# A change to a kernel

A Trainium2 kernel in raw Bass. Each change is traced through the code before it is run; then its result is given, and at the end why.

## The kernel

This version passes the check below. Parts that the changes do not touch are left out, as marked.

~~~python
from contextlib import ExitStack
import concourse.bass as bass
from concourse import mybir
F32 = mybir.dt.float32
BF16 = mybir.dt.bfloat16
I32 = mybir.dt.int32
ALU = mybir.AluOpType
ACT = mybir.ActivationFunctionType
AX_X = mybir.AxisListType.X
P = 128
BIG = 1.0e30
def gnn_layer(nc, x, src, dst, etype, w_q, w_k, w_v, attn_bias, out_w, out_b, gamma, beta, out):
    N, HID = x.shape
    E = src.shape[0]
    R, H, _, D = w_q.shape
    RH = R * H
    TILES = -(-N // P)
    NPAD = TILES * P
    LASTN = N - (TILES - 1) * P
    ROWS = -(-E // P)
    FULL = E // P
    TAIL = E - FULL * P
    B = 4
    STEPS = -(-(ROWS + TILES - 1) // (2 * B)) * 2 * B
    NB = STEPS // B
    NI = NB // 2
# ... lines 27 to 52 stand in the diff
        def sem(name):
# ... lines 54 to 60 stand in the diff
        ident = sb("ident", [P, P])
        ones = sb("ones", [P, P])
        step_id = sb("step_id", [P, ROWT])
# ... lines 64 to 80 left out
        tile_i = sb("tile_i", [1, RROWS], I32)
        crow = sb("crow", [1, RROWS])
        cplus = sb("cplus", [1, RROWS])
# ... lines 84 to 106 stand in the diff
        shl = flat_l[:, 0:2 * ROWT * P].rearrange("p (n k e) -> p n k e", n=2, k=ROWT)
        ints = erow[:].rearrange("p k a e -> p (k a e)")
# ... lines 109 to 112 left out
        fell = sb("fell", [P, 1])
        unsorted_i = sb("unsorted_i", [1, 1], I32)
        oh_lo, oh_lo_t, dst_rep, same, below, above = (flat_a[:, n * P:(n + 1) * P] for n in range(6))
        count, prefix, start, oh_hi, here = (flat_l[:, n * TILES:(n + 1) * TILES] for n in range(5))
# ... lines 117 to 145 stand in the diff
        s = {n: sem(n) for n in (
# ... lines 147 to 158 stand in the diff
        def upto(b):
            return b + CREDIT + 1
# ... lines 161 to 169 stand in the diff
            sp.dma_start(chk[0:CHK_P - 1, CHK_C:CHK_C + 1], dst[CHK_C:E].rearrange("(p c) -> p c", c=CHK_C)[:, 0:1],
                         allow_slow_non_contiguous=True).then_inc(s["s_chk"], 16)
# ... lines 172 to 183 left out
                    sp.sem_inc(s["sp_turn"], 1)
# ... lines 185 to 188 left out
                    sp.sem_inc(s["sp_turn"], 1)
# ... lines 190 to 195 left out
            sp.wait_ge(s["sch"], DLOC_DONE)
            sp.dma_start(dflat[:, 1:ROWT * P * P + 1].rearrange("o (k p e) -> (o p) k e", k=ROWT, e=P), erf[:, 3, :, :]).then_inc(s["s_dfl"], 16)
            sp.dma_start(dflat[:, 0:1], neg5[:, 0:1]).then_inc(s["s_dfl"], 16)
            sp.dma_start(dflat[:, ROWT * P * P + 1:ROWT * P * P + 2], neg5[:, 1:2]).then_inc(s["s_dfl"], 16)
# ... lines 200 to 205 stand in the diff
                done = s["tab_out0"] if j == 0 else s["tab_out1"]
                sp.wait_ge(s["tab_dve"], len(DVE_R) * (t + 1))
                sp.sem_inc(s["sp_turn"], 1)
                sp.wait_ge(s["tab_act"], len(ACT_R) * (t + 1))
                sp.sem_inc(s["sp_turn"], 1)
# ... lines 211 to 218 left out
                    sp.sem_inc(s["sp_turn"], 1)
# ... lines 220 to 223 left out
            for t in range(TILES - 3, TILES):
# ... lines 225 to 230 stand in the diff
            sp.wait_ge(s["s_out"], 32)
        @block.gpsimd
        def _(pool):
# ... lines 234 to 236 left out
            nc.gpsimd.memset(neg5[:], -5.0e5).then_inc(s["s_pad"], 1)
# ... lines 238 to 243 stand in the diff
            nc.gpsimd.affine_select(out=ident[:], in_=ident[:], compare_op=ALU.not_equal, fill=1.0, base=0,
# ... lines 245 to 267 left out
            with pool.Fori(0, NI) as i:
                for j in range(2):
# ... lines 270 to 272 left out
                    done = s["kq0"] if j == 0 else s["kq1"]
# ... lines 274 to 276 left out
            with pool.Fori(0, NB // 4) as i:
                for q in range(4):
                    pool.wait_ge(s["vist_ready"], upto(4 * i + q))
                    pool.sem_inc(s["pool_turn"], 1)
                    for k in range(B):
                        nc.gpsimd.indirect_dma_start(vg[:, q, k, :], None, v_tab,
# ... lines 283 to 289 stand in the diff
                    act.dma_start(kst[:, j, r, HID:KW], attn_bias[r:r + 1, :].broadcast_to((P, H))).then_inc(s["s_bias"], 16)
            for n, w in ((0, w_k), (1, w_v), (2, w_q)):
                for r in range(R):
                    act.dma_start(w_all[:, r, n, :].rearrange("k (h d) -> k h d", h=H), w[r].rearrange("h k d -> k h d")).then_inc(s["s_w"], 16)
# ... lines 294 to 312 left out
            act.wait_ge(s["edges_rdy"], 1)
            def stage_indices(b, j):
                nc.scalar.copy(ist[:, j, 0, :], kidx[:, bass.ds(B * b, B)])
# ... lines 316 to 354 stand in the diff
            for q in range(2):
                stage_value_indices(q, q)
            with act.Fori(0, NB // 4) as i:
                for q in range(4):
                    b = 4 * i + q
                    act.wait_ge(s["wv_ready"], upto(b - 2))
                    act.sem_inc(s["act_turn"], 1)
# ... lines 362 to 368 stand in the diff
                    act.wait_ge(s["o_mm"], t - 1)
                nc.scalar.copy(agt[:, t % 2, :], bank[t % 2][:, 0:P]).then_inc(s["o_cp"], 1)
# ... lines 371 to 374 left out
        def _(pe):
            mm = nc.tensor.matmul
            for name in ("mlt_ready", "fb_ready", "tmax_mm", "c_ohtp", "c_ex", "c_den", "d_ohtp", "d_ex", "v_mm"):
                pe.sem_inc(s[name], CREDIT)
# ... lines 379 to 385 stand in the diff
            pe.wait_ge(s["s_const"], 4)
            pe.wait_ge(s["chk_done"], 2)
            mm(bank[0][0:1, 0:1], fell[0:CHK_P, :], ones[0:CHK_P, 0:1], start=True, stop=True).then_inc(s["fell_ps"], 1)
# ... lines 389 to 392 left out
                    pe.sem_inc(s["pe_turn"], 1)
# ... lines 394 to 400 left out
                    pe.sem_inc(s["pe_turn"], 1)
# ... lines 402 to 405 left out
                    pe.sem_inc(s["pe_turn"], 1)
                    mm(bank[2][:, 0:TILES], oh_lo_t, start, start=True, stop=True).then_inc(s["sort_rk"], 1)
            pe.wait_ge(s["sch"], CPLUS_DONE)
            mm(bank[0][:, 0:RROWS], ones[0:1, :], cplus[:], start=True, stop=True).then_inc(s["sch_ps"], 1)
            pe.wait_ge(s["sch"], ADDR_DONE)
            for n in range(2):
# ... lines 412 to 418 stand in the diff
                    pe.wait_ge(s["sch"], SHIFT_DONE)
                if n >= 2:
                    pe.wait_ge(s["tr_sb"], n - 1)
                for k in range(ROWT):
                    last = nc.tensor.transpose(bank[3 + n % 2][:, k * P:(k + 1) * P], erf[:, n, k, :], ident[:])
# ... lines 424 to 442 left out
            with pe.Fori(1, TILES // 2) as i:
                for j in range(2):
# ... lines 445 to 525 stand in the diff
                pe.sem_inc(s["pe_turn"], 1)
                for k in range(B):
                    last = mm(agg_ps[:, bass.ds(at[k], HID)], oh[:, q, k, :], prod[:, q % 2, k, :],
# ... lines 529 to 545 left out
            for t in range(TILES):
                if t >= 2:
                    pe.wait_ge(s["o_cp"], t - 1)
                nc.tensor.transpose(bank[t % 2][:, 0:P], agg[:, t, :], ident[:]).then_inc(s["o_tr"], 1)
                if t >= 1:
                    project(t - 1)
            project(TILES - 1)
# ... lines 553 to 559 stand in the diff
                    self.sem, self.n, self.base = s[name], 0, base
                def link(self, ins):
                    self.n += 1
                    ins.then_inc(self.sem, 1)
                    dve.wait_ge(self.sem, self.base + self.n)
# ... lines 565 to 628 left out
            sch = Chain("sch")
# ... lines 630 to 638 left out
                V.tensor_scalar(less[:, k, :], bank[0][:, 0:RROWS], step_id[:, k:k + 1], None, ALU.is_lt).then_inc(s["dve_turn"], 1)
# ... lines 640 to 642 left out
            sch.link(V.tensor_copy(row_i[:], row_f[:]))
            assert sch.n == ROWI_DONE
# ... lines 645 to 658 stand in the diff
            sch.link(V.tensor_tensor(erf[:, 0, :, :], erf[:, 0, :, :], esf[:, :, 2, :], ALU.add))
            sch.link(V.tensor_scalar(erf[:, 1, :, :], esf[:, :, 1, :], float(R), None, ALU.mult))
            sch.link(V.tensor_tensor(erf[:, 1, :, :], erf[:, 1, :, :], esf[:, :, 2, :], ALU.add))
            sch.link(V.tensor_copy(erf[:, 2, :, :], esf[:, :, 2, :]))
# ... lines 663 to 676 stand in the diff
            V.tensor_scalar(tpen[:], tmask[:], 1.0, BIG, ALU.subtract, ALU.mult).then_inc(s["edges_rdy"], 1)
            dve.wait_ge(s["s_wot"], 1)
            V.tensor_copy(wo_t[:], bank[7][:, 0:P]).then_inc(s["dve_turn"], 1)
            V.memset(fwd[:, 1, B * P - 1:B * P], -BIG).then_inc(s["dve_turn"], 1)
            V.memset(x_n[:, TILES - 1, :], 0.0).then_inc(s["dve_turn"], 1)
            dve.wait_ge(s["s_bias"], 32 * R)
            def table_tile(t, j, free):
                if free is not None:
                    dve.wait_ge(*free)
                for r in DVE_R:
# ... lines 687 to 689 left out
                    V.tensor_scalar(qst[:, j, r, :], bank[r][:, 2 * HID:3 * HID], SCALE, None, ALU.mult).then_inc(s["tab_dve"], 1)
            for t in range(2):
                table_tile(t, t, None)
            with dve.Fori(1, TILES // 2) as i:
# ... lines 694 to 700 stand in the diff
                last.then_inc(done, 1)
# ... lines 702 to 773 stand in the diff
                dve.wait_ge(s["v_mm"], upto(b - 2))
                dve.wait_ge(s[f"v{slot}"], landed)
# ... lines 776 to 834 left out
~~~

## The check

Each version is built for the chip and then run in the instruction-level simulator with its race detector on. The run must end, and the outputs must be finite and agree with the reference within bounds. A version can fail by a data race, a semaphore race, a deadlock, NaN or inf, wrong values, a read of memory that it has not written, or a refusal by the build. The simulator fills memory that was never written with NaN and refuses most reads of bytes that still belong to an earlier tile.

## Change 1, to the kernel above

~~~diff
--- before.py
+++ after.py
@@ -27,26 +27,29 @@
     ROWT = -(-STEPS // P)
     RROWS = ROWS + 1
     KW = HID + H
-    PERB = 12
-    TBANKS = -(-TILES // PERB)
+    LAG = 24
+    SPAN = B * (LAG - 2) - (B - 1)
+    WIN = B * RH
     SCALE = 1.0 / (D ** 0.5)
     DVE_R = list(range(0, R, 2))
     ACT_R = list(range(1, R, 2))
     CPLUS_DONE = 3
     ROWI_DONE = CPLUS_DONE + 5
-    ADDR_DONE = ROWI_DONE + 4 + 2 * (TBANKS - 1)
+    ADDR_DONE = ROWI_DONE + 4
     DLOC_DONE = ADDR_DONE + 7
     SHIFT_DONE = DLOC_DONE + 3
     CHK_P = max(p for p in range(1, P + 1) if E % p == 0)
     CHK_C = E // CHK_P
     assert CHK_C + 10 <= ROWT * 3 * P
-    assert HID == P and H * D == P and 0 < TAIL < P and B * P == 512 and PERB * RH <= 512
+    assert HID == P and H * D == P and 0 < TAIL < P and B * P == 512
+    assert LAG % 2 == 0 and SPAN + 1 < STEPS
     rec = nc.dram_tensor("edge_rows", [RROWS, 3 * P], I32).ap()
     srt = nc.dram_tensor("sorted_edge_rows", [ROWS, 3 * P], I32).ap()
     k_tab = nc.dram_tensor("k_table", [NPAD * R, KW], F32).ap()
     v_tab = nc.dram_tensor("v_table", [NPAD * R, HID], F32).ap()
     q_tab = nc.dram_tensor("q_table", [NPAD * R, HID], F32).ap()
     dflat = nc.dram_tensor("local_dst", [1, ROWT * P * P + 2], F32).ap()
+    pen_rows = nc.dram_tensor("run_penalty", [1, ROWT * P * P], F32).ap()
     with ExitStack() as ctx:
         def sb(name, shape, dt=F32):
             return ctx.enter_context(nc.sbuf_tensor(name, shape, dt))
@@ -54,7 +57,8 @@
             return ctx.enter_context(nc.semaphore(name))
         psum = ctx.enter_context(nc.psum_tensor("psum", [P, 8 * 512], F32))
         bank = [psum[:, 512 * n:512 * (n + 1)] for n in range(8)]
-        node_ps = psum[:, 5 * 512:8 * 512]
+        ml_ps, back_ps, win_t = (bank[0], bank[1]), bank[2], bank[3][:, 0:WIN]
+        turn_ps, exp_ps, win_d = (bank[4], bank[5]), bank[6], bank[7][:, 0:WIN]
         agg_ps = psum[:, 0:TILES * HID]
         iota_n = sb("iota_n", [P, P])
         iota_i = sb("iota_i", [P, P], I32)
@@ -84,23 +88,26 @@
         row_f = sb("row_f", [P, ROWT])
         row_i = sb("row_i", [P, ROWT], I32)
         tile_f = sb("tile_f", [P, ROWT])
-        ge1 = sb("ge1", [P, ROWT])
-        ge2 = sb("ge2", [P, ROWT])
         addr2 = sb("addr2", [P, ROWT, 2])
         addr_row = sb("addr_row", [1, 2, ROWT * P], I32)
+        rel_row = sb("rel_row", [1, STEPS], I32)
+        acc_row = sb("acc_row", [1, NB + 1], I32)
+        spans = sb("spans", [1, STEPS - SPAN - 1])
+        long_i = sb("long_i", [1, 2], I32)
+        zeros = sb("zeros", [1, WIN], BF16)
         erow = sb("erow", [P, ROWT, 3, P], I32)
         kidx = sb("kidx", [P, ROWT * P])
         qidx = sb("qidx", [P, ROWT * P])
         ety = sb("ety", [P, ROWT * P])
         dloc = sb("dloc", [P, ROWT * P])
-        pen = sb("pen", [P, ROWT * P])
         islast = sb("islast", [P, ROWT * P])
         tmask = sb("tmask", [P, STEPS, R])
         tpen = sb("tpen", [P, STEPS, R])
         logit = sb("logit", [P, STEPS, H])
         prob = sb("prob", [P, STEPS, H])
-        attn = sb("attn", [P, STEPS, H])
-        flat_l, flat_p, flat_a = (t[:].rearrange("p s h -> p (s h)") for t in (logit, prob, attn))
+        work = sb("work", [P, 2 * B * (KW + HID) + 2 * B * HID + 4 * B * P])
+        flat_l, flat_p = (t[:].rearrange("p s h -> p (s h)") for t in (logit, prob))
+        flat_a = work[:]
         erf = flat_p[:, 0:6 * ROWT * P].rearrange("p (n k e) -> p n k e", n=6, k=ROWT)
         esf = flat_a[:, 0:3 * ROWT * P].rearrange("p (k n e) -> p k n e", k=ROWT, n=3)
         less = flat_a[:, 3 * ROWT * P:3 * ROWT * P + ROWT * RROWS].rearrange("p (k c) -> p k c", k=ROWT)
@@ -117,29 +124,31 @@
         dst_f, lo_f, hi_f, before, rank, spot_f = (flat_l[:, 5 * TILES + n:5 * TILES + n + 1] for n in range(6))
         lo_i, hi_i, rank_i = (ints[:, CHK_C + 7 + n:CHK_C + 8 + n] for n in range(3))
         ist = sb("ist", [P, 2, 2, B], I32)
-        pst = sb("pst", [P, 2, B])
-        ring = sb("ring", [P, 2 * B * (KW + HID)])
+        ring = work[:, 0:2 * B * (KW + HID)]
         kg = ring[:, 0:2 * B * KW].rearrange("p (j b c) -> p j b c", j=2, b=B)
         qg = ring[:, 2 * B * KW:].rearrange("p (j b c) -> p j b c", j=2, b=B)
         vg = ring[:, 0:4 * B * HID].rearrange("p (j b c) -> p j b c", j=4, b=B)
-        prod = sb("prod", [P, 2, B, HID])
+        prod = work[:, 2 * B * (KW + HID):2 * B * (KW + 2 * HID)].rearrange("p (j b c) -> p j b c", j=2, b=B)
         lsum = sb("lsum", [P, 2, B, H])
         ml = sb("ml", [P, 2, B, R, H])
-        oh = sb("oh", [P, 4, B, P])
-        oht = sb("oht", [P, 2, B, P], BF16)
+        oh = work[:, 2 * B * (KW + 2 * HID):].rearrange("p (j b n) -> p j b n", j=4, b=B)
+        oht = sb("oht", [P, 2, B, P])
+        oht_v = sb("oht_v", [P, 2, B, P], BF16)
         pen_s = sb("pen_s", [RH, 2, B * P])
         fwd = sb("fwd", [RH, 2, B * P])
         fe = sb("fe", [P, 2, B, RH])
-        sel = sb("sel", [P, 2, B * R, 3 * H])
+        sel3 = sb("sel3", [P, 2, B * R, 3 * H])
+        sel = sb("sel", [P, 2, B * R, H])
         tsel = sb("tsel", [P, 2, B, H])
         zed = sb("zed", [P, 2, B, H])
         pm = sb("pm", [P, 2, B, R, H])
         att = sb("att", [P, 2, B, H])
-        node_f = sb("node_f", [P, TBANKS * 512])
-        node3 = sb("node3", [P, TBANKS * 512 // H, 3, H], BF16)
+        node_max = sb("node_max", [P, (TILES + B - 1) * RH])
+        node_sum = sb("node_sum", [P, (TILES + B - 1) * RH])
+        node3 = sb("node3", [P, TILES * R, 3, H], BF16)
         agg = logit[:].rearrange("p s h -> p (s h)")[:, 0:TILES * HID].rearrange("p (t c) -> p t c", t=TILES)
         hh = prob[:].rearrange("p s h -> p (s h)")[:, 0:TILES * HID].rearrange("p (t c) -> p t c", t=TILES)
-        sq = attn[:].rearrange("p s h -> p (s h)")[:, 0:TILES * HID].rearrange("p (t c) -> p t c", t=TILES)
+        sq = work[:, 0:TILES * HID].rearrange("p (t c) -> p t c", t=TILES)
         agt = sb("agt", [P, 2, P])
         mu = sb("mu", [P, TILES])
         var = sb("var", [P, TILES])
@@ -147,12 +156,12 @@
             "s_x s_xs0 s_xs1 s_w s_wo s_vecs s_bias s_pad s_ip s_rec s_lastd s_const s_id s_wot "
             "s_chk chk_done fell_ps flag_rdy in_order sort_mask sort_in sort_dve sort_oh sort_zero sort_cnt sort_add sort_base sort_start "
             "sort_t sort_tc sort_rk sort_spot sort_out sort_placed sort_back "
-            "sch sch_ps s_erow s_dfl s_shl addr_ps addr_rdy tr_ps tr_sb edges_rdy zero_rdy "
+            "sch sch_ps s_erow s_dfl s_shl s_prow pen0 pen1 addr_ps addr_rdy tr_ps tr_sb edges_rdy zero_rdy "
             "xt_ps xt_sb tab_mm tab_dve tab_act tab_out0 tab_out1 "
-            "ist_ready pst_ready kq0 kq1 logit_done ml_ready oh_ready mlt_ready pens_ready f_ready fb_ready fe_ready tmax_mm "
-            "nmax_rdy dve_b dve_c dve_d dve_v dve_t "
+            "ist_ready kq0 kq1 logit_done ml_ready oh_ready mlt_ready f_ready fb_ready fe_ready tmax_mm "
+            "long_rdy t_acc d_acc win_zero dve_b dve_c dve_d dve_v dve_t "
             "c_oh c_ohtp c_oht c_ex c_sel c_z c_p c_pm c_den "
-            "nden_rdy zero2 split1 split2 attn_done d_oh d_ohtp d_oht d_ex d_sel "
+            "nden_rdy split d_oh d_ohtp d_oht d_ex d_sel "
             "vist_ready v0 v1 v2 v3 wv_ready v_mm agg_rdy "
             "o_tr o_cp o_mm o_ev fin s_out sq_ask sq_got pool_turn act_turn sp_turn pe_turn dve_turn").split()}
         CREDIT = 4
@@ -161,9 +170,14 @@
         x_full = x[0:(TILES - 1) * P, :].rearrange("(t p) d -> p t d", p=P)
         out_full = out[0:(TILES - 1) * P, :].rearrange("(t p) d -> p t d", p=P)
         block = ctx.enter_context(nc.Block())
-        def addr_of(pe, which, step):
-            return pe.value_load(addr_row[0:1, which, bass.ds(step, 1)], min_val=0,
-                                 max_val=(TILES - 1) * P if which else (TBANKS - 1) * 512 + PERB * RH)
+        def pairs(engine, first, end, batch):
+            with engine.Fori(first // 2, end // 2) as i:
+                for j in range(2):
+                    batch(2 * i + j, j)
+        def short_of(engine):
+            return engine.value_load(long_i[0:1, 1:2], min_val=0, max_val=1)
+        def long_of(engine):
+            return engine.value_load(long_i[0:1, 0:1], min_val=0, max_val=1)
         @block.sync
         def _(sp):
             sp.dma_start(chk[:, 0:CHK_C], dst.rearrange("(p c) -> p c", p=CHK_P)).then_inc(s["s_chk"], 16)
@@ -200,6 +214,8 @@
             sp.wait_ge(s["s_dfl"], 48)
             sp.dma_start(shl[:, 0, :, :], dflat[:, 0:ROWT * P * P].rearrange("o (k p e) -> (o p) k e", k=ROWT, e=P)).then_inc(s["s_shl"], 16)
             sp.dma_start(shl[:, 1, :, :], dflat[:, 2:ROWT * P * P + 2].rearrange("o (k p e) -> (o p) k e", k=ROWT, e=P)).then_inc(s["s_shl"], 16)
+            sp.wait_ge(s["sch"], SHIFT_DONE)
+            sp.dma_start(pen_rows.rearrange("o (k p e) -> (o p) k e", k=ROWT, e=P), erf[:, 5, :, :]).then_inc(s["s_prow"], 16)
             def load_tile(t, j):
                 sp.dma_start(xs[:, j, :], x[bass.ds(t * P, P), :]).then_inc(s["s_xs0"] if j == 0 else s["s_xs1"], 16)
             def store_tile(t, j):
@@ -225,6 +241,16 @@
                 store_tile(t, t % 2)
             sp.dma_start(x_n[:, 0:TILES - 1, :], x_full).then_inc(s["s_x"], 16)
             sp.dma_start(x_n[0:LASTN, TILES - 1, :], x[(TILES - 1) * P:N, :]).then_inc(s["s_x"], 16)
+            def load_penalty(b, j):
+                sp.dma_start(pen_s[:, j, :], pen_rows[:, bass.ds(B * P * b, B * P)].broadcast_to((RH, B * P))).then_inc(s["pen0"] if j == 0 else s["pen1"], 16)
+            sp.wait_ge(s["s_prow"], 16)
+            load_penalty(0, 0)
+            load_penalty(1, 1)
+            with sp.Fori(0, NI - 1) as i:
+                for j in range(2):
+                    sp.wait_ge(s["f_ready"], upto(2 * i + j))
+                    sp.sem_inc(s["sp_turn"], 1)
+                    load_penalty(2 * i + j + 2, j)
             sp.wait_ge(s["fin"], 1)
             sp.dma_start(out_full, sq[:, 0:TILES - 1, :]).then_inc(s["s_out"], 16)
             sp.dma_start(out[(TILES - 1) * P:N, :], sq[0:LASTN, TILES - 1, :]).then_inc(s["s_out"], 16)
@@ -238,6 +264,7 @@
             nc.gpsimd.iota(iota_i[:], [[1, P]], base=0, channel_multiplier=0).then_inc(s["s_const"], 1)
             nc.gpsimd.iota(crow_i[:], [[1, RROWS]], base=0, channel_multiplier=0).then_inc(s["s_const"], 1)
             nc.gpsimd.iota(step_i[:], [[P, ROWT]], base=0, channel_multiplier=1).then_inc(s["s_const"], 1)
+            nc.gpsimd.memset(zeros[:], 0.0)
             nc.gpsimd.memset(ones[:], 1.0).then_inc(s["s_const"], 1)
             nc.gpsimd.memset(ident[:], 0.0).then_inc(s["s_id"], 1)
             pool.wait_ge(s["s_id"], 1)
@@ -283,7 +310,7 @@
                                                      bass.IndirectOffsetOnAxis(ap=ist[:, q // 2, q % 2, k:k + 1], axis=0)).then_inc(s[f"v{q}"], 16)
         @block.scalar
         def _(act):
-            for name in ("ist_ready", "pst_ready", "pens_ready", "fe_ready", "c_oht", "c_p", "d_oht", "vist_ready"):
+            for name in ("ist_ready", "fe_ready", "c_oht", "c_p", "d_oht", "vist_ready"):
                 act.sem_inc(s[name], CREDIT)
             for j in range(2):
                 for r in range(R):
@@ -316,39 +343,48 @@
                 nc.scalar.copy(ist[:, j, 1, :], qidx[:, bass.ds(B * b, B)]).then_inc(s["ist_ready"], 1)
             stage_indices(0, 0)
             stage_indices(1, 1)
-            with act.Fori(0, NI) as i:
-                for j in range(2):
-                    b = 2 * i + j
-                    act.wait_ge(s["logit_done"], upto(b))
-                    act.sem_inc(s["act_turn"], 1)
-                    stage_indices(b + 2, j)
-                    act.wait_ge(s["mlt_ready"], upto(b - 2))
-                    act.sem_inc(s["act_turn"], 1)
-                    nc.scalar.copy(pst[:, j, :], pen[:, bass.ds(B * b, B)]).then_inc(s["pst_ready"], 1)
-                    act.wait_ge(s["mlt_ready"], upto(b))
-                    nc.scalar.copy(pen_s[:, j, :], bank[2 + j][0:RH, :]).then_inc(s["pens_ready"], 1)
-                    act.wait_ge(s["tmax_mm"], upto(b - 2))
-                    act.wait_ge(s["fb_ready"], upto(b))
-                    act.sem_inc(s["act_turn"], 1)
-                    for k in range(B):
-                        last = nc.scalar.activation(fe[:, j, k, :], bank[4][:, (j * B + k) * RH:(j * B + k + 1) * RH], ACT.Copy,
-                                                    scale=islast[:, bass.ds(B * b + k, 1)])
-                    last.then_inc(s["fe_ready"], 1)
-            def one_hot_back(b, j, ready, done, used):
-                act.wait_ge(used, upto(b - 2))
-                act.wait_ge(ready, upto(b))
-                nc.scalar.copy(oht[:, j, :, :].rearrange("p b n -> p (b n)"), bank[j]).then_inc(done, 1)
+            def logits_batch(b, j):
+                act.wait_ge(s["logit_done"], upto(b))
+                act.sem_inc(s["act_turn"], 1)
+                stage_indices(b + 2, j)
+            def last_edges(b, j):
+                act.wait_ge(s["tmax_mm"], upto(b - 2))
+                act.wait_ge(s["fb_ready"], upto(b))
+                act.sem_inc(s["act_turn"], 1)
+                for k in range(B):
+                    last = nc.scalar.activation(fe[:, j, k, :], back_ps[:, (j * B + k) * RH:(j * B + k + 1) * RH], ACT.Copy,
+                                                scale=islast[:, bass.ds(B * b + k, 1)])
+                last.then_inc(s["fe_ready"], 1)
+            def one_hot_back(b, j):
+                act.wait_ge(s["c_ex"], upto(b - 2))
+                act.wait_ge(s["c_ohtp"], upto(b))
+                nc.scalar.copy(oht[:, j, :, :].rearrange("p b n -> p (b n)"), turn_ps[j]).then_inc(s["c_oht"], 1)
             def exponential(b, j):
                 act.wait_ge(s["c_z"], upto(b))
                 act.sem_inc(s["act_turn"], 1)
                 nc.scalar.activation(prob[:, bass.ds(B * b, B), :], zed[:, j, :, :], ACT.Exp).then_inc(s["c_p"], 1)
-            one_hot_back(0, 0, s["c_ohtp"], s["c_oht"], s["c_ex"])
-            with act.Fori(0, NI - 1) as i:
-                for j in range(2):
-                    one_hot_back(2 * i + j + 1, 1 - j, s["c_ohtp"], s["c_oht"], s["c_ex"])
-                    exponential(2 * i + j, j)
-            one_hot_back(NB - 1, 1, s["c_ohtp"], s["c_oht"], s["c_ex"])
-            exponential(NB - 2, 0)
+            def both_batches(b, j):
+                logits_batch(b, j)
+                exponential(b - LAG, j)
+                last_edges(b, j)
+                one_hot_back(b - LAG + 1, 1 - j)
+            def logits_only(b, j):
+                logits_batch(b, j)
+                last_edges(b, j)
+            def softmax_only(b, j):
+                one_hot_back(b + 1, 1 - j)
+                exponential(b, j)
+            pairs(act, 0, LAG, logits_only)
+            act.wait_ge(s["long_rdy"], 1)
+            with act.If(short_of(act) > 0):
+                one_hot_back(0, 0)
+                pairs(act, LAG, NB, both_batches)
+            with act.If(long_of(act) > 0):
+                pairs(act, LAG, NB, logits_only)
+                one_hot_back(0, 0)
+                pairs(act, 0, NB - LAG, softmax_only)
+            pairs(act, NB - LAG, NB - 2, softmax_only)
+            softmax_only(NB - 2, 0)
             exponential(NB - 1, 1)
             def stage_value_indices(b, q):
                 nc.scalar.copy(ist[:, q // 2, q % 2, :], kidx[:, bass.ds(B * b, B)]).then_inc(s["vist_ready"], 1)
@@ -362,7 +398,7 @@
                     stage_value_indices(b + 2, (q + 2) % 4)
                     act.wait_ge(s["d_ex"], upto(b - 2))
                     act.wait_ge(s["d_ohtp"], upto(b))
-                    nc.scalar.copy(oht[:, q % 2, :, :].rearrange("p b n -> p (b n)"), bank[7]).then_inc(s["d_oht"], 1)
+                    nc.scalar.copy(oht_v[:, q % 2, :, :].rearrange("p b n -> p (b n)"), bank[7]).then_inc(s["d_oht"], 1)
             for t in range(TILES):
                 act.wait_ge(s["o_tr"], t + 1)
                 if t >= 2:
@@ -379,7 +415,11 @@
             def addrs_of(which, b):
                 return nc.values_load_multi_w_load_instructions(
                     addr_row[0:1, which, bass.ds(B * b, B)], engines=[mybir.EngineType.PE], min_val=0,
-                    max_val=(TILES - 1) * P if which else TBANKS * 512 - RH, skip_runtime_bounds_check_because="tiles are clamped to TILES - 1 when the schedule is made")[1]
+                    max_val=(TILES - 1) * (P if which else RH), skip_runtime_bounds_check_because="tiles are clamped to TILES - 1 when the schedule is made")[1]
+            def window_addrs_of(b):
+                return nc.values_load_multi_w_load_instructions(
+                    rel_row[0:1, bass.ds(B * b, B)], engines=[mybir.EngineType.PE], min_val=0, max_val=WIN - RH,
+                    skip_runtime_bounds_check_because="a step is at most one node tile on from the step before")[1]
             pe.wait_ge(s["s_id"], 2)
             pe.wait_ge(s["s_wo"], 16)
             nc.tensor.transpose(bank[7][:, 0:P], wo_raw[:], ident[:]).then_inc(s["s_wot"], 1)
@@ -412,7 +452,7 @@
                 for k in range(ROWT):
                     last = mm(bank[1 + n][0:1, k * P:(k + 1) * P], addr2[:, k, n:n + 1], ident[:], start=True, stop=True)
             last.then_inc(s["addr_ps"], 1)
-            for n in range(6):
+            for n in range(5):
                 if n == 0:
                     pe.wait_ge(s["sch"], DLOC_DONE)
                 if n == 4:
@@ -445,81 +485,97 @@
                     table_tile(2 * i + j, j, 16 * i + 16, False)
             table_tile(TILES - 1, 0, 16 * (TILES // 2 + 1), False)
             pe.wait_ge(s["zero_rdy"], 1)
-            with pe.Fori(0, NI) as i:
-                for j in range(2):
-                    b = 2 * i + j
-                    at = addrs_of(0, b)
-                    pe.wait_ge(s["pst_ready"], upto(b))
-                    pe.wait_ge(s["f_ready"], upto(b - 2))
-                    pe.wait_ge(s["ml_ready"], upto(b))
-                    pe.sem_inc(s["pe_turn"], 1)
-                    for k in range(B):
-                        nc.tensor.transpose(bank[j][0:RH, k * P:(k + 1) * P], ml[:, j, k, :, :].rearrange("p r h -> p (r h)"), ident[:])
-                    for k in range(B):
-                        last = nc.tensor.transpose(bank[2 + j][0:RH, k * P:(k + 1) * P], pst[:, j, k:k + 1].broadcast_to((P, RH)), ident[:])
-                    last.then_inc(s["mlt_ready"], 1)
-                    pe.wait_ge(s["fe_ready"], upto(b - 2))
-                    pe.wait_ge(s["f_ready"], upto(b))
-                    pe.sem_inc(s["pe_turn"], 1)
-                    for k in range(B):
-                        last = nc.tensor.transpose(bank[4][:, (j * B + k) * RH:(j * B + k + 1) * RH], fwd[:, j, k * P:(k + 1) * P], ident[0:RH, 0:RH])
-                    last.then_inc(s["fb_ready"], 1)
-                    pe.wait_ge(s["oh_ready"], upto(b))
-                    pe.wait_ge(s["fe_ready"], upto(b))
-                    pe.sem_inc(s["pe_turn"], 1)
-                    for k in range(B):
-                        last = mm(node_ps[:, bass.ds(at[k], RH)], oh[:, j, k, :], fe[:, j, k, :],
-                                  start=False, stop=True, skip_group_check=True)
-                    last.then_inc(s["tmax_mm"], 1)
-            def turn(b, out_bank, j4, made, turned):
-                pe.wait_ge(made, upto(b))
-                for k in range(B):
-                    last = nc.tensor.transpose(out_bank[:, k * P:(k + 1) * P], oh[:, j4, k, :], ident[:])
-                last.then_inc(turned, 1)
-            def expand(b, out_bank, j, back, expanded):
-                at = addrs_of(0, b)
-                pe.wait_ge(back, upto(b))
+            def masked_logits(b, j):
+                pe.wait_ge(s["f_ready"], upto(b - 2))
+                pe.wait_ge(s["ml_ready"], upto(b))
                 pe.sem_inc(s["pe_turn"], 1)
                 for k in range(B):
-                    last = mm(out_bank[:, 3 * k * RH:3 * (k + 1) * RH], oht[:, j, k, :],
-                              node3[:].rearrange("p g n h -> p (g n h)")[:, bass.ds(at[k] * 3, 3 * RH)], start=True, stop=True)
-                last.then_inc(expanded, 1)
-            def add_up(b, j, j4):
-                at = addrs_of(0, b)
+                    last = nc.tensor.transpose(ml_ps[j][0:RH, k * P:(k + 1) * P], ml[:, j, k, :, :].rearrange("p r h -> p (r h)"), ident[:])
+                last.then_inc(s["mlt_ready"], 1)
+            def maxima_back(b, j):
+                pe.wait_ge(s["fe_ready"], upto(b - 2))
+                pe.wait_ge(s["f_ready"], upto(b))
+                pe.sem_inc(s["pe_turn"], 1)
+                for k in range(B):
+                    last = nc.tensor.transpose(back_ps[:, (j * B + k) * RH:(j * B + k + 1) * RH], fwd[:, j, k * P:(k + 1) * P], ident[0:RH, 0:RH])
+                last.then_inc(s["fb_ready"], 1)
+            def to_nodes(window, at, one_hot, values, done):
+                mm(window, zeros[0:1, 0:P], zeros[0:1, :], start=True, stop=True)
+                for k in range(B):
+                    last = mm(window[:, bass.ds(at[k], RH)], one_hot[:, k, :], values[:, k, :],
+                              start=False, stop=True, skip_group_check=True)
+                last.then_inc(done, 1)
+            def maxima_to_nodes(b, j):
+                at = window_addrs_of(b)
+                pe.wait_ge(s["oh_ready"], upto(b))
+                pe.wait_ge(s["t_acc"], upto(b - 1))
+                pe.wait_ge(s["fe_ready"], upto(b))
+                pe.sem_inc(s["pe_turn"], 1)
+                to_nodes(win_t, at, oh[:, j, :, :], fe[:, j, :, :], s["tmax_mm"])
+            def sums_to_nodes(b, j):
+                at = window_addrs_of(b)
+                pe.wait_ge(s["d_acc"], upto(b - 1))
                 pe.wait_ge(s["c_pm"], upto(b))
                 pe.sem_inc(s["pe_turn"], 1)
+                to_nodes(win_d, at, oh[:, 2 + j, :, :], pm[:, j, :, :, :].rearrange("p b r h -> p b (r h)"), s["c_den"])
+            def turn_c(b, j):
+                pe.wait_ge(s["c_oht"], upto(b - 2))
+                pe.wait_ge(s["c_oh"], upto(b))
                 for k in range(B):
-                    last = mm(node_ps[:, bass.ds(at[k], RH)], oh[:, j4, k, :],
-                              pm[:, j, k, :, :].rearrange("p r h -> p (r h)"), start=False, stop=True, skip_group_check=True)
-                last.then_inc(s["c_den"], 1)
-            pe.wait_ge(s["nmax_rdy"], 1)
-            def turn_c(b, q):
-                pe.wait_ge(s["c_oht"], upto(b - 2))
-                turn(b, bank[q % 2], q % 4, s["c_oh"], s["c_ohtp"])
-            def expand_c(b, q):
-                pe.wait_ge(s["c_sel"], upto(b - 2))
-                expand(b, bank[2 + q % 2], q % 2, s["c_oht"], s["c_ex"])
-            turn_c(0, 0)
-            expand_c(0, 0)
-            turn_c(1, 1)
-            expand_c(1, 1)
-            with pe.Fori(0, NB // 4 - 1) as i:
-                for q in range(4):
-                    b = 4 * i + q + 1
-                    turn_c(b + 1, q + 2)
-                    add_up(b - 1, q % 2, q)
-                    expand_c(b + 1, q + 2)
-            for b in range(NB - 3, NB - 1):
-                turn_c(b + 1, b + 1)
-                add_up(b - 1, (b - 1) % 2, (b - 1) % 4)
-                expand_c(b + 1, b + 1)
-            add_up(NB - 2, 0, 2)
-            add_up(NB - 1, 1, 3)
+                    last = nc.tensor.transpose(turn_ps[j][:, k * P:(k + 1) * P], oh[:, 2 + j, k, :], ident[:])
+                last.then_inc(s["c_ohtp"], 1)
+            def expand_c(b, j, maxima):
+                at = addrs_of(0, b)
+                pe.wait_ge(s["c_sel"], upto(b - 1))
+                pe.wait_ge(s["c_oht"], upto(b))
+                pe.wait_ge(s["t_acc"], upto(maxima))
+                pe.sem_inc(s["pe_turn"], 1)
+                for k in range(B):
+                    last = mm(exp_ps[:, k * RH:(k + 1) * RH], oht[:, j, k, :], node_max[:, bass.ds(at[k], RH)], start=True, stop=True)
+                last.then_inc(s["c_ex"], 1)
+            def both_batches(b, j):
+                masked_logits(b, j)
+                maxima_back(b, j)
+                sums_to_nodes(b - LAG, j)
+                maxima_to_nodes(b, j)
+                turn_c(b - LAG + 1, 1 - j)
+                expand_c(b - LAG + 1, 1 - j, b - 1)
+            def logits_only(b, j):
+                masked_logits(b, j)
+                maxima_back(b, j)
+                maxima_to_nodes(b, j)
+            def softmax_only(b, j):
+                turn_c(b + 1, 1 - j)
+                expand_c(b + 1, 1 - j, NB - 1)
+                sums_to_nodes(b, j)
+            pairs(pe, 0, LAG, logits_only)
+            pe.wait_ge(s["long_rdy"], 1)
+            with pe.If(short_of(pe) > 0):
+                turn_c(0, 0)
+                expand_c(0, 0, LAG - 2)
+                pairs(pe, LAG, NB, both_batches)
+            with pe.If(long_of(pe) > 0):
+                pairs(pe, LAG, NB, logits_only)
+                turn_c(0, 0)
+                expand_c(0, 0, NB - 1)
+                pairs(pe, 0, NB - LAG, softmax_only)
+            pairs(pe, NB - LAG, NB - 2, softmax_only)
+            softmax_only(NB - 2, 0)
+            sums_to_nodes(NB - 1, 1)
             pe.wait_ge(s["nden_rdy"], 1)
             def turn_and_expand_d(b, q):
                 pe.wait_ge(s["d_sel"], upto(b - 1))
-                turn(b, bank[7], q, s["d_oh"], s["d_ohtp"])
-                expand(b, bank[7], q % 2, s["d_oht"], s["d_ex"])
+                pe.wait_ge(s["d_oh"], upto(b))
+                for k in range(B):
+                    last = nc.tensor.transpose(bank[7][:, k * P:(k + 1) * P], oh[:, q, k, :], ident[:])
+                last.then_inc(s["d_ohtp"], 1)
+                at = addrs_of(0, b)
+                pe.wait_ge(s["d_oht"], upto(b))
+                pe.sem_inc(s["pe_turn"], 1)
+                for k in range(B):
+                    last = mm(bank[7][:, 3 * k * RH:3 * (k + 1) * RH], oht_v[:, q % 2, k, :],
+                              node3[:].rearrange("p g n h -> p (g n h)")[:, bass.ds(at[k] * 3, 3 * RH)], start=True, stop=True)
+                last.then_inc(s["d_ex"], 1)
             def aggregate(b, q):
                 at = addrs_of(1, b)
                 pe.wait_ge(s["wv_ready"], upto(b))
@@ -553,7 +609,7 @@
         @block.vector
         def _(dve):
             V = nc.vector
-            for name in ("logit_done", "ml_ready", "oh_ready", "f_ready", "c_oh", "c_sel", "c_z", "c_pm", "d_oh", "d_sel", "wv_ready"):
+            for name in ("logit_done", "ml_ready", "oh_ready", "f_ready", "t_acc", "d_acc", "c_oh", "c_sel", "c_z", "c_pm", "d_oh", "d_sel", "wv_ready"):
                 dve.sem_inc(s[name], CREDIT)
             class Chain:
                 def __init__(self, name, base=0):
@@ -645,14 +701,22 @@
             sch.link(V.tensor_tensor(tile_f[:], step_id[:], row_f[:], ALU.subtract))
             sch.link(V.tensor_scalar(tile_f[:], tile_f[:], float(TILES - 1), None, ALU.min))
             sch.link(V.tensor_scalar(addr2[:, :, 0], tile_f[:], float(RH), None, ALU.mult))
-            for m in range(1, TBANKS):
-                sch.link(V.tensor_scalar(ge1[:], tile_f[:], float(PERB * m), float(512 - PERB * RH), ALU.is_ge, ALU.mult))
-                sch.link(V.tensor_tensor(addr2[:, :, 0], addr2[:, :, 0], ge1[:], ALU.add))
             sch.link(V.tensor_scalar(addr2[:, :, 1], tile_f[:], float(P), None, ALU.mult))
             assert sch.n == ADDR_DONE
             dve.wait_ge(s["addr_ps"], 1)
             V.tensor_copy(addr_row[:, 0, :], bank[1][0:1, :]).then_inc(s["addr_rdy"], 1)
             V.tensor_copy(addr_row[:, 1, :], bank[2][0:1, :]).then_inc(s["addr_rdy"], 1)
+            dve.wait_ge(s["addr_rdy"], 2)
+            by_batch = addr_row[:, 0, 0:STEPS].rearrange("o (b k) -> o b k", k=B)
+            V.tensor_tensor(rel_row[:].rearrange("o (b k) -> o b k", k=B), by_batch, by_batch[:, :, 0:1].broadcast_to((1, NB, B)), ALU.subtract).then_inc(s["addr_rdy"], 1)
+            V.memset(acc_row[:, 0:1], 0).then_inc(s["addr_rdy"], 1)
+            V.tensor_copy(acc_row[:, 1:NB + 1], by_batch[:, :, 0]).then_inc(s["addr_rdy"], 1)
+            V.tensor_tensor(spans[:], addr_row[:, 0, 0:STEPS - SPAN - 1], addr_row[:, 0, SPAN + 1:STEPS], ALU.is_equal).then_inc(s["addr_rdy"], 1)
+            dve.wait_ge(s["addr_rdy"], 6)
+            V.tensor_reduce(fell[0:1, :], spans[:], AX_X, ALU.max).then_inc(s["addr_rdy"], 1)
+            dve.wait_ge(s["addr_rdy"], 7)
+            V.tensor_copy(long_i[:, 0:1], fell[0:1, :])
+            V.tensor_scalar(long_i[:, 1:2], fell[0:1, :], 0.0, None, ALU.is_equal).then_inc(s["long_rdy"], 1)
             dve.wait_ge(s["s_erow"], 16 * ROWT)
             sch.link(V.tensor_copy(esf[:], erow[:]))
             sch.link(V.tensor_scalar(erf[:, 0, :, :], esf[:, :, 0, :], float(R), None, ALU.mult))
@@ -663,14 +727,14 @@
             sch.link(V.tensor_tensor(erf[:, 3, :, :], esf[:, :, 1, :], addr2[:, :, 1:2].broadcast_to((P, ROWT, P)), ALU.subtract))
             assert sch.n == DLOC_DONE
             dve.wait_ge(s["s_shl"], 32)
-            sch.link(V.tensor_tensor(erf[:, 4, :, :], erf[:, 3, :, :], shl[:, 0, :, :], ALU.not_equal))
-            sch.link(V.tensor_scalar(erf[:, 4, :, :], erf[:, 4, :, :], -BIG, None, ALU.mult))
-            sch.link(V.tensor_tensor(erf[:, 5, :, :], erf[:, 3, :, :], shl[:, 1, :, :], ALU.not_equal))
+            sch.link(V.tensor_tensor(erf[:, 4, :, :], erf[:, 3, :, :], shl[:, 1, :, :], ALU.not_equal))
+            sch.link(V.tensor_tensor(erf[:, 5, :, :], erf[:, 3, :, :], shl[:, 0, :, :], ALU.not_equal))
+            sch.link(V.tensor_scalar(erf[:, 5, :, :], erf[:, 5, :, :], -BIG, None, ALU.mult))
             assert sch.n == SHIFT_DONE
-            for n, t in enumerate((kidx, qidx, ety, dloc, pen, islast)):
+            for n, t in enumerate((kidx, qidx, ety, dloc, islast)):
                 dve.wait_ge(s["tr_ps"], n + 1)
                 V.tensor_copy(t[:], bank[3 + n % 2]).then_inc(s["tr_sb"], 1)
-            dve.wait_ge(s["tr_sb"], 6)
+            dve.wait_ge(s["tr_sb"], 5)
             for r in range(R):
                 V.tensor_scalar(tmask[:, :, r], ety[:, 0:STEPS], float(r), None, ALU.is_equal).then_inc(s["dve_turn"], 1)
             dve.wait_ge(s["dve_turn"], ROWT + R)
@@ -694,7 +758,12 @@
                 for j in range(2):
                     table_tile(2 * i + j, j, (s["tab_out0"] if j == 0 else s["tab_out1"], 48 * i))
             table_tile(TILES - 1, 0, (s["tab_out0"], 48 * (TILES // 2)))
-            V.memset(node_ps, 0.0).then_inc(s["zero_rdy"], 1)
+            V.memset(node_max[:], 0.0).then_inc(s["win_zero"], 1)
+            V.memset(node_sum[:], 0.0).then_inc(s["win_zero"], 1)
+            V.memset(win_d, 0.0).then_inc(s["win_zero"], 1)
+            V.memset(win_t, 0.0).then_inc(s["zero_rdy"], 1)
+            dve.wait_ge(s["win_zero"], 3)
+            dve.wait_ge(s["zero_rdy"], 1)
             def one_hots(b, slot, done):
                 for k in range(B):
                     last = V.tensor_scalar(oh[:, slot, k, :], iota_n[:], dloc[:, bass.ds(B * b + k, 1)], None, ALU.is_equal)
@@ -702,72 +771,102 @@
             def per_type(t, b):
                 return t[:, bass.ds(B * b, B), :].unsqueeze(3).broadcast_to((P, B, R, H))
             PER_B = 3
-            with dve.Fori(0, NI) as i:
-                for j in range(2):
-                    b = 2 * i + j
-                    c = Chain("dve_b", PER_B * b)
-                    dve.wait_ge(s["kq0"] if j == 0 else s["kq1"], 32 * B * i + 32 * B)
-                    c.link(V.tensor_tensor(prod[:, j, :, :], kg[:, j, :, 0:HID], qg[:, j, :, :], ALU.mult))
-                    c.link(V.tensor_reduce(lsum[:, j, :, :], prod[:, j, :, :].rearrange("p b (h d) -> p b h d", h=H), AX_X, ALU.add))
-                    V.tensor_tensor(logit[:, bass.ds(B * b, B), :], lsum[:, j, :, :], kg[:, j, :, HID:KW], ALU.add).then_inc(s["logit_done"], 1)
-                    dve.wait_ge(s["tmax_mm"], upto(b - 2))
-                    dve.wait_ge(s["logit_done"], upto(b))
-                    c.link(V.tensor_tensor(ml[:, j, :, :, :], logit[:, bass.ds(B * b, B), :].unsqueeze(2).broadcast_to((P, B, R, H)),
-                                           per_type(tmask, b), ALU.mult))
-                    V.tensor_tensor(ml[:, j, :, :, :], ml[:, j, :, :, :], per_type(tpen, b), ALU.add).then_inc(s["ml_ready"], 1)
-                    one_hots(b, j, s["oh_ready"])
-                    dve.wait_ge(s["f_ready"], upto(b - 1))
-                    dve.wait_ge(s["mlt_ready"], upto(b))
-                    dve.wait_ge(s["pens_ready"], upto(b))
-                    V.tensor_tensor_scan(fwd[:, j, :], pen_s[:, j, :], bank[j][0:RH, :], fwd[:, 1 - j, B * P - 1:B * P],
-                                         ALU.add, ALU.max).then_inc(s["f_ready"], 1)
-                    assert c.n == PER_B
-            def split_nodes(tag):
-                c = Chain(tag)
-                f = node_f[:].rearrange("p (g h) -> p g h", h=H)
-                c.link(V.tensor_copy(node_f[:], node_ps))
-                c.link(V.tensor_copy(node3[:, :, 0, :], f))
-                c.link(V.tensor_tensor(f, f, node3[:, :, 0, :], ALU.subtract))
-                c.link(V.tensor_copy(node3[:, :, 1, :], f))
-                c.link(V.tensor_tensor(f, f, node3[:, :, 1, :], ALU.subtract))
-                c.link(V.tensor_copy(node3[:, :, 2, :], f))
-            def pick_type(c, b, j, src_bank, expanded, taken):
+            def logits_batch(b, j):
+                c = Chain("dve_b", PER_B * b)
+                dve.wait_ge(s["kq0"] if j == 0 else s["kq1"], 16 * B * (b - j) + 32 * B)
+                c.link(V.tensor_tensor(prod[:, j, :, :], kg[:, j, :, 0:HID], qg[:, j, :, :], ALU.mult))
+                c.link(V.tensor_reduce(lsum[:, j, :, :], prod[:, j, :, :].rearrange("p b (h d) -> p b h d", h=H), AX_X, ALU.add))
+                V.tensor_tensor(logit[:, bass.ds(B * b, B), :], lsum[:, j, :, :], kg[:, j, :, HID:KW], ALU.add).then_inc(s["logit_done"], 1)
+                dve.wait_ge(s["tmax_mm"], upto(b - 2))
+                dve.wait_ge(s["logit_done"], upto(b))
+                c.link(V.tensor_tensor(ml[:, j, :, :, :], logit[:, bass.ds(B * b, B), :].unsqueeze(2).broadcast_to((P, B, R, H)),
+                                       per_type(tmask, b), ALU.mult))
+                V.tensor_tensor(ml[:, j, :, :, :], ml[:, j, :, :, :], per_type(tpen, b), ALU.add).then_inc(s["ml_ready"], 1)
+                one_hots(b, j, s["oh_ready"])
+                assert c.n == PER_B
+            def scan(b, j):
+                dve.wait_ge(s["f_ready"], upto(b - 1))
+                dve.wait_ge(s["fb_ready"], upto(b - 2))
+                dve.wait_ge(s["pen0"] if j == 0 else s["pen1"], 8 * (b - j) + 16)
+                dve.wait_ge(s["mlt_ready"], upto(b))
+                V.tensor_tensor_scan(fwd[:, j, :], pen_s[:, j, :], ml_ps[j][0:RH, :], fwd[:, 1 - j, B * P - 1:B * P],
+                                     ALU.add, ALU.max).then_inc(s["f_ready"], 1)
+            def take_window(b, nodes, window, summed, taken):
+                at = dve.value_load(acc_row[0:1, bass.ds(b, 1)], min_val=0, max_val=(TILES - 1) * RH)
+                dve.wait_ge(taken, upto(b - 2))
+                dve.sem_inc(s["dve_turn"], 1)
+                dve.wait_ge(summed, upto(b - 1))
+                dve.sem_inc(s["dve_turn"], 1)
+                V.tensor_tensor(nodes[:, bass.ds(at, WIN)], nodes[:, bass.ds(at, WIN)], window, ALU.add).then_inc(taken, 1)
+            def pick_type(c, b, sel, src_bank, parts, tsel, expanded, taken):
                 dve.wait_ge(expanded, upto(b))
-                c.link(V.tensor_tensor(sel[:, j, :, :], src_bank[:, 0:3 * B * RH].rearrange("p (g n) -> p g n", n=3 * H),
-                                       tmask[:].rearrange("p s r -> p (s r)")[:, bass.ds(B * R * b, B * R)].unsqueeze(2).broadcast_to((P, B * R, 3 * H)),
+                c.link(V.tensor_tensor(sel, src_bank[:, 0:parts * B * RH].rearrange("p (g n) -> p g n", n=parts * H),
+                                       tmask[:].rearrange("p s r -> p (s r)")[:, bass.ds(B * R * b, B * R)].unsqueeze(2).broadcast_to((P, B * R, parts * H)),
                                        ALU.mult))
                 dve.sem_inc(taken, 1)
-                c.link(V.tensor_reduce(tsel[:, j, :, :], sel[:, j, :, :].rearrange("p (b r) (n h) -> p b h (r n)", b=B, h=H), AX_X, ALU.add))
-            dve.wait_ge(s["tmax_mm"], upto(NB - 1))
-            split_nodes("split1")
-            V.memset(node_ps, 0.0).then_inc(s["nmax_rdy"], 1)
+                c.link(V.tensor_reduce(tsel, sel.rearrange("p (b r) (n h) -> p b h (r n)", b=B, h=H), AX_X, ALU.add))
             PER_C = 3
-            def softmax_batch(b, j, slot, ahead):
+            def shifted_logits(b, j):
                 c = Chain("dve_c", PER_C * b)
-                pick_type(c, b, j, bank[2 + j], s["c_ex"], s["c_sel"])
+                pick_type(c, b, sel[:, j, :, :], exp_ps, 1, tsel[:, j, :, :], s["c_ex"], s["c_sel"])
                 c.link(V.tensor_tensor(zed[:, j, :, :], logit[:, bass.ds(B * b, B), :], tsel[:, j, :, :], ALU.subtract))
                 V.tensor_scalar(zed[:, j, :, :], zed[:, j, :, :], 0.0, None, ALU.min).then_inc(s["c_z"], 1)
+                assert c.n == PER_C
+            def exponentials_by_type(b, j):
                 dve.wait_ge(s["c_den"], upto(b - 2))
-                if ahead:
-                    one_hots(b + 2, (slot + 2) % 4, s["c_oh"])
                 dve.wait_ge(s["c_p"], upto(b))
                 V.tensor_tensor(pm[:, j, :, :, :], prob[:, bass.ds(B * b, B), :].unsqueeze(2).broadcast_to((P, B, R, H)),
                                 per_type(tmask, b), ALU.mult).then_inc(s["c_pm"], 1)
-                assert c.n == PER_C
-            one_hots(0, 0, s["c_oh"])
-            one_hots(1, 1, s["c_oh"])
-            with dve.Fori(0, NB // 4 - 1) as i:
-                for j4 in range(4):
-                    softmax_batch(4 * i + j4, j4 % 2, j4, True)
-            for j4 in range(4):
-                softmax_batch(NB - 4 + j4, j4 % 2, j4, j4 < 2)
-            dve.wait_ge(s["c_den"], upto(NB - 1))
-            split_nodes("split2")
+            def take_max(b):
+                take_window(b, node_max, win_t, s["tmax_mm"], s["t_acc"])
+            def take_sum(b):
+                take_window(b, node_sum, win_d, s["c_den"], s["d_acc"])
+            def both_batches(b, j):
+                logits_batch(b, j)
+                take_max(b)
+                shifted_logits(b - LAG, j)
+                scan(b, j)
+                exponentials_by_type(b - LAG, j)
+                take_sum(b - LAG)
+                one_hots(b - LAG + 1, 3 - j, s["c_oh"])
+            def logits_only(b, j):
+                logits_batch(b, j)
+                take_max(b)
+                scan(b, j)
+            def softmax_only(b, j):
+                shifted_logits(b, j)
+                take_sum(b)
+                one_hots(b + 1, 3 - j, s["c_oh"])
+                exponentials_by_type(b, j)
+            pairs(dve, 0, LAG, logits_only)
+            dve.wait_ge(s["long_rdy"], 1)
+            with dve.If(short_of(dve) > 0):
+                one_hots(0, 2, s["c_oh"])
+                pairs(dve, LAG, NB, both_batches)
+                take_max(NB)
+            with dve.If(long_of(dve) > 0):
+                pairs(dve, LAG, NB, logits_only)
+                take_max(NB)
+                one_hots(0, 2, s["c_oh"])
+                pairs(dve, 0, NB - LAG, softmax_only)
+            pairs(dve, NB - LAG, NB - 2, softmax_only)
+            softmax_only(NB - 2, 0)
+            shifted_logits(NB - 1, 1)
+            take_sum(NB - 1)
+            exponentials_by_type(NB - 1, 1)
+            take_sum(NB)
+            c = Chain("split")
+            sums = node_sum[:, 0:TILES * RH].rearrange("p (g h) -> p g h", h=H)
+            dve.wait_ge(s["d_acc"], upto(NB - 1))
+            for n in range(2):
+                c.link(V.tensor_copy(node3[:, :, n, :], sums))
+                c.link(V.tensor_tensor(sums, sums, node3[:, :, n, :], ALU.subtract))
+            c.link(V.tensor_copy(node3[:, :, 2, :], sums))
             V.memset(psum[:, 0:7 * 512], 0.0).then_inc(s["nden_rdy"], 1)
             PER_D = 5
             def value_batch(b, j, slot, ahead, landed):
                 c = Chain("dve_d", PER_D * b)
-                pick_type(c, b, j, bank[7], s["d_ex"], s["d_sel"])
+                pick_type(c, b, sel3[:, j, :, :], bank[7], 3, tsel[:, j, :, :], s["d_ex"], s["d_sel"])
                 c.link(V.tensor_scalar(tsel[:, j, :, :], tsel[:, j, :, :], 1e-12, None, ALU.add))
                 c.link(V.reciprocal(tsel[:, j, :, :], tsel[:, j, :, :]))
                 c.link(V.tensor_tensor(att[:, j, :, :], prob[:, bass.ds(B * b, B), :], tsel[:, j, :, :], ALU.mult))
~~~

### Trace

**Step 1. The diff, hunk by hunk.**
- Constants: `PERB`/`TBANKS` go; `LAG = 24`, `SPAN = B * (LAG - 2) - (B - 1)` = 85 and `WIN = B * RH` come; `ADDR_DONE` shrinks; DRAM `pen_rows` is new.
- PSUM: three-bank `node_ps` is replaced by `ml_ps` (banks 0, 1), `back_ps` (2), `win_t` (3), `turn_ps` (4, 5), `exp_ps` (6), `win_d` (7).
- SBUF: `attn`, `pen`, `pst`, `node_f` go; `work` holds `ring`, `prod`, `oh`, `flat_a`, `sq`; `rel_row`, `acc_row`, `spans`, `long_i`, `zeros`, `node_max`, `node_sum`, `oht_v`, `sel3` are new.
- Semaphores: `pens_ready`, `pst_ready`, `nmax_rdy` and others go; `t_acc`, `d_acc`, `long_rdy`, `pen0/1`, `win_zero`, `s_prow` come.
- SP: the penalty goes out to DRAM and returns broadcast, per batch.
- Pool: memset of `zeros`.
- ACT, PE, DVE: logits and softmax run together, 24 batches apart, in the short branch; one after the other in the long branch.
- DVE schedule: `rel_row`, `acc_row`, `long_i` are made; five transposes instead of six; node sums are split once.

**Step 2. Schedule counts.** The removed loop had 2 links per extra bank, and `ADDR_DONE` drops exactly `2 * (TBANKS - 1)`. SHIFT still has three links. `erf` slots 0 to 4 are transposed for five targets, `tr_sb` waits for 5, and slot 5 goes to `pen_rows` after SHIFT_DONE. `addr_rdy` runs 2, then four increments to 6, then 7, matching its waits. These close.

**Step 3. Penalty double buffer.** `load_penalty(0,0)` and `(1,1)` put 16 on each of `pen0`, `pen1`. The scan waits `8 * (b - j) + 16`: b=0 gives 16, b=2 gives 32, b=3 (j=1) gives 32. A reload for b+2 waits `f_ready` upto(b), which is the scan that read the slot. One DMA at a time uses each semaphore, and the Trainium skill's page on DMA asks for one semaphore per in-flight slot. That holds here.

**Step 4. Is `zeros` written before PE reads it?** The memset has no increment; the following memset of `ones` increments `s_const`, and `pe.wait_ge(s["s_const"], 4)` precedes the read. `zeros` lies on partition 0 and `ones` covers that partition as well, so the same Pool core does both in order. Closed.

**Step 5. Aliases in `work`.** `esf`, `less` and the sort arrays are read before `edges_rdy`, and gathers into `ring` need `ist_ready` at `upto(b)`, and ACT raises it past `CREDIT` only after `edges_rdy`. Logits use `oh` slots 0, 1 and softmax uses 2, 3. The value phase, which uses all four, begins after `take_sum(NB)` and the split. No overlap in time appears from these lines; the tail is left out.

**Step 6. What does a count of `t_acc` or `d_acc` mean?** `upto(b)` is `b + CREDIT + 1` with CREDIT 4. Both names stand in DVE's credit list, so they start at 4. `take_window(b, ...)` waits `summed` upto(b - 1) and adds at `acc_row[b]`. Since `acc_row[0]` is 0 and `acc_row[1 + b]` is batch b's first address, it takes the window of batch b-1. It then increments `taken`. After `take_sum(0)` the value is 5 = upto(0), and after `take_sum(b)` it is upto(b), though only windows up to b-1 have been read. So upto(b-1) says only that window b-2 has been read.

**Step 7. Is `win_t` safe with that count?** PE's `maxima_to_nodes(b)` waits `t_acc` upto(b - 1), meaning `take_max(b-1)`, which read window b-2. It then clears the bank still holding window b-1. Another path orders it: it follows `maxima_back(b)`, which waits `f_ready` upto(b). DVE issues `scan(b)` after `take_max(b)` in both `logits_only` and `both_batches`. DVE is a strict FIFO, and `one_hots` too, marking only its last instruction, relies on earlier work being done. So `win_t` is covered by the scan rather than by `t_acc`.

**Step 8. Is `win_d` covered the same way?** The PE lines are `pe.wait_ge(s["d_acc"], upto(b - 1))` and `pe.wait_ge(s["c_pm"], upto(b))`, then `to_nodes(win_d, ...)`, whose first act is `mm(window, zeros..., start=True)`. In DVE's `both_batches` the order is `exponentials_by_type(b - LAG, j)`, which raises `c_pm`, and only then `take_sum(b - LAG)`.

First trip, b = 24, softmax batch 0: PE needs `d_acc` ≥ 4, met by the credit alone, and `c_pm` ≥ 5, met by the exponentials. DVE is then about to run `take_sum(0)`, which reads `win_d`. Nothing orders it against PE's write of bank 7.

Second trip, batch 1: PE needs `d_acc` ≥ 5, which `take_sum(0)` gave, and `c_pm` ≥ 6. `take_sum(1)` must read window 0 while PE is free to zero it.

A middle trip, batch 10: PE needs 14, and the value after `take_sum(9)` is 14. `take_sum(10)`, which reads window 9, is still to come. The last short trip has the same shape.

Could another wait help? PE's waits before `sums_to_nodes` in that trip are `f_ready`, `ml_ready` and `fe_ready`, all raised before `exponentials_by_type`. `take_sum` waits only `d_acc` upto(b-2) and `c_den` upto(b-1), and it first does a `value_load`. Nothing PE waits on follows `take_sum(b')`.

**Step 9. Does the short branch run?** A tile must cover more than 86 steps, about 11,000 edges, for `long_i[0]` to become 1. With `ROWT * P` = 512 columns (a whole bank is copied to each target) there are at most 512 steps for all tiles, so evenly spread edges stay far below 86 per tile. The input lines are not shown, but short is by far the likelier branch. In `softmax_only`, `take_sum(b)` stands before `exponentials_by_type(b)`, so the long branch and the tail are ordered by `c_pm`.

**Step 10. The same count in `expand_c`.** In the short branch, batch c = b-23 may need windows up to c + 22 = b-1, as 4c + 3 + 85 = 4c + 88. The wait is `t_acc` upto(b-1), which covers windows only up to b-2. `f_ready(b)` earlier in the trip again covers `take_max(b)`. This confirms that the author counts `taken` as windows read, one lower than the credit makes it.

**Step 11. Weighing.** Waits that are met too early cause no hang. The TensorE write and VectorE read of bank 7 are unordered on every short trip. The Trainium skill's page on PSUM says that such a pair on one bank and quadrant raises a collision and that the reader mostly gets wrong data. Lost partial sums could also give wrong values, but the race detector should meet the unordered pair first. The forecast is a data race on `win_d`.

Verdict before the run: it fails with a data race (chance of passing: 12 in 100).

### Result

The version failed with a data race.

~~~text
PsumBankConflict: PSUM bank conflict (core 0): DVE WRITE(psum) and the earlier Activation READ(psum) both use PSUM bank 3, partitions 0-31, and nothing orders them: the earlier instruction is Activation instruction #204 and engine DVE is only synchronized with Activation instructions through #198.
Prior Instruction I-597 : ACT Activation out=[dt.float32@qst_set+384:[[1280, 128], [1, 128]]] in=[dt.float32@psum_set+1792:[[4096, 128], [1, 128]], 0, 0.25, 0] func=ActivationFunctionType.Identity  update:S[tab_act]++1
Current Instruction I-3945 : DVE Memset out=[dt.float32@psum_set+1536:[[4096, 128], [1, 160]]] mode=Const constant=0  update:S[zero_rdy]++1
~~~

## Trying a fix

The message sets DVE's memset of 160 columns at `psum_set+1536`, which is `win_t` in bank 3, against Activation instruction #204, the earlier read at `psum_set+1792` that fills `qst` and raises `tab_act`. DVE is synchronized with Activation only through #198. The old memset touched banks 5 to 7; the changed line clears a bank that type 3 of the last node tile still uses. DVE must wait for `len(ACT_R) * TILES` counts, the last count SP expects. Placed before `zero_rdy`, that wait also covers bank 1, which PE overwrites later. Step 8's `win_d` fault is separate. `take_window(0)` takes no real window, so `t_acc` and `d_acc` need `CREDIT - 1`. That cures `win_d`, the final `t_acc` wait and the `d_acc` wait before the split alike.

~~~diff
--- before.py
+++ after.py
@@ -610,6 +610,8 @@
         def _(dve):
             V = nc.vector
-            for name in ("logit_done", "ml_ready", "oh_ready", "f_ready", "t_acc", "d_acc", "c_oh", "c_sel", "c_z", "c_pm", "d_oh", "d_sel", "wv_ready"):
+            for name in ("logit_done", "ml_ready", "oh_ready", "f_ready", "c_oh", "c_sel", "c_z", "c_pm", "d_oh", "d_sel", "wv_ready"):
                 dve.sem_inc(s[name], CREDIT)
+            for name in ("t_acc", "d_acc"):
+                dve.sem_inc(s[name], CREDIT - 1)
             class Chain:
                 def __init__(self, name, base=0):
@@ -762,4 +764,5 @@
             V.memset(node_sum[:], 0.0).then_inc(s["win_zero"], 1)
             V.memset(win_d, 0.0).then_inc(s["win_zero"], 1)
+            dve.wait_ge(s["tab_act"], len(ACT_R) * TILES)
             V.memset(win_t, 0.0).then_inc(s["zero_rdy"], 1)
             dve.wait_ge(s["win_zero"], 3)
~~~

The last `tab_act` count follows the bank 3 read, so the memset is ordered. With a start of 3, `take_window(b)` leaves `upto(b - 1)`, exactly when window b-1 has been read. `take_sum(b)` waits only for `c_den` of batch b-1, and `take_max(NB)` precedes the tail, so no cycle appears. The risks are left-out ACT table lines and a further conflict in the new bank layout that this early stop hid; a pass is still likelier than not. Chance of passing: 73 in 100.

The patched version passed the check.

The pass shows that the two hunks together leave no fault the check sees; neither was run alone, nor the patched version on a chip. The patch cures the fault and keeps the change. It gives up the overlap of the `win_t` memset with ACT's last table copies, and the lower start makes PE's `d_acc` wait and each `take_window`'s own `taken` wait stand for one more window read. So `take_sum(b)` waits not only for `c_den` but also for `take_sum(b-1)`, which makes no cycle. The final `t_acc` wait had its count corrected, but `take_max(NB)` was already ordered there by `c_oh`, which `turn_c` awaits before that `expand_c`, or before an earlier one. That the bank 3 read belongs to "the last node tile", and that the left-out ACT lines add no later table read, are guesses; likely both hold.

## Why change 1 failed

The rule that decides the case is that two engines may not touch one PSUM bank and the same 32 partitions unordered. It comes from the message and from the Trainium skill's PSUM page. Before the change the table products used banks 0 to 4 and the memset banks 5 to 7, so different banks protected it from ACT's reads of those products.

A run on a chip can go wrong if the two overlap: that page reports an error and mostly wrong data for the reader, while a write that collided only with a read landed intact.

The second fault, read from the code and not shown by a run, has its own rule: a buffer may be cleared only after the read of its last contents, so the count awaited must stand for that read unless another wait orders it, as the scan does for `win_t`.

The trace in hindsight. The forecast was right, by a wrong cause. Step 11 decided it, with "a data race on `win_d`"; the run stopped earlier, at the memset of `win_t`. No step compared the new banks with the table phase's banks; Step 7 tested `win_t` only from its first PE write on.

False in Step 8: "Nothing PE waits on follows `take_sum(b')`". `one_hots` follows it and raises `c_oh`, which `turn_c` awaits, though only after the window was cleared, so the suspicion stands. No run shows that second fault by itself; the patched version removes it by starting `t_acc` and `d_acc` one lower, the slip that Step 10 noticed.

Step 9 guesses the branch. The results settle neither it nor Step 7's cover by the scan. Step 5 puts the start of the value phase after the split, which holds for DVE's one-hots but not for Pool's value gathers into `ring`: these await ACT's value indices, which ACT begins to stage right after `exponential(NB - 1, 1)`.

To carry over. When a change moves a PSUM buffer to other banks, list for its first write every other engine that used those banks in the phase before, and find what orders each one's last access before that write, be it one wait or a chain of them.
